# A change to a kernel

A Trainium2 kernel in raw Bass. Each change is traced through the code before it is run; then its result is given, and at the end why.

## The inputs

From the reference program:

~~~python
kernel_name = 'mk_prb_d1_jaxref_r4_610d8c'
~~~

The reference program's inputs, by name, type and shape:

~~~text
L0_attn_x: float32 [1, 2048, 512]
L0_attn_Wq: float32 [512, 512]
L0_attn_Wkv: float32 [512, 256]
L0_attn_Wo: float32 [512, 512]
L0_attn_bo: float32 [512]
L0_ffn_gate_W_packed: int32 [4096, 256]
L0_ffn_gate_scales: float32 [4096, 16]
L0_ffn_up_W_packed: int32 [4096, 256]
L0_ffn_up_scales: float32 [4096, 16]
L0_ffn_down_W_packed: int32 [512, 2048]
L0_ffn_down_scales: float32 [512, 128]
~~~

## The kernel

This version passes the check below. Parts that the changes do not touch are left out, as marked.

~~~python
import math
from collections import namedtuple
from contextlib import ExitStack
import numpy as np
import concourse.bass as bass
from concourse import mybir
F32 = mybir.dt.float32
F32R = mybir.dt.float32r
F16 = mybir.dt.float16
BF16 = mybir.dt.bfloat16
I32 = mybir.dt.int32
ALU = mybir.AluOpType
# ... lines 13 to 15 left out
P = 128
T, C = 2048, 512
HEADS, KVH, HD = 16, 4, 32
# ... lines 19 to 22 left out
KT = C // P
CH = 512
NCH = T // CH
TPC = CH // P
NT = T // P
# ... lines 28 to 33 left out
AUG = 8
# ... lines 35 to 45 left out
VPARTS = 4
TURN = 32
PSHIFT = 15 * math.log(2)
BLOCKS = [(TPC * c + i, m) for c in range(NCH) for i in range(TPC) for m in range(c + 1)]
NBLK = len(BLOCKS)
TILE_END = [sum(t <= tile for t, _ in BLOCKS) for tile in range(NT)]
# ... lines 52 to 54 left out
NPART = len(PARTS)
PART_OF = {n: PARTS.index((t, m // 2)) for n, (t, m) in enumerate(BLOCKS)}
# ... lines 57 to 64 left out
def row_block(t, j, low):
    a, count = j // (2 * TPC), part_columns(PARTS.index((t, j // (2 * TPC)))) // P
    return 2 * ROOM[t] + 4 * TPC * a + j % (2 * TPC) + (count if low else 0)
# ... lines 68 to 78 stand in the diff
    def put(table, at, what):
        at -= LEAD
        table[at if at >= 0 else at + SLOTS].append((int(at < 0), what))
# ... lines 82 to 85 left out
    for p, (t, a) in enumerate(PARTS):
        at = TILE_START[t] + t // TPC + PART_LAG[t // TPC][a]
        put(tables.part_at, at, p)
        put(tables.turn_at, at + TURN_LAG, p)
        if p in LAST_PART:
            put(tables.values_at, at + VALUES_LAG, t // 2)
            if t // 2 % 2:
                put(tables.copy_at, at + VALUES_LAG + 1, t // TPC)
    return tables
PLAN = plan()
DECODE_FROM = (8, 18, 28)
DECODE_AT = {s + step: (m, step) for m, s in enumerate(DECODE_FROM) for step in range(5)}
ROWS_HI_AT = {s + 5: m for m, s in enumerate(DECODE_FROM)}
# ... lines 99 to 106 stand in the diff
ROW_SUMS_AT, LAST_SUMS_AT = 3, 45
ADD_PARTS_AT, NORMALISE_AT, BIAS_AT = (5, 7, 9), 32, 11
OUTPUT_HI_AT, OUTPUT_LO_AT = 38, 39
# ... lines 110 to 126 left out
def build(nc, x, Wq, Wkv, Wo, bo, packed, scales, augq, augk, out):
    x_d = x.rearrange("b t c -> (b t) c")
    out_d = out.rearrange("b t c -> (b t) c")
    q_s = nc.dram_tensor("q_parts", [2, HEADS * HD, T], F32, kind="Internal").ap()
    k_s = nc.dram_tensor("k_parts", [2, KVH * HD, T], F32, kind="Internal").ap()
    v_s = nc.dram_tensor("v_parts", [KVH, P, NT, 4 * HD], F16, kind="Internal").ap()
    aug_s = nc.dram_tensor("aug_rows", [HEADS * AUG, T], F32, kind="Internal").ap()
    r_s = nc.dram_tensor("l_recips", [2, T], F32, kind="Internal").ap()
    o_s = nc.dram_tensor("o_heads", [2, HEADS, HD, T], F16, kind="Internal").ap()
    os_s = nc.dram_tensor("column_scales", [2, C], F32, kind="Internal").ap()
    w_s = nc.dram_tensor("wo_tops", [P], F32, kind="Internal").ap()
    with ExitStack() as ctx:
        def sb(name, shape, dt, c=ctx):
            return c.enter_context(nc.sbuf_tensor(name, shape, dt))
        def sem(name):
            return ctx.enter_context(nc.semaphore(name))
# ... lines 143 to 150 stand in the diff
        lacc = [sb(f"lacc{b}", [P, NT, NCH], F32) for b in range(2)]
        lsum = sb("lsum", [P, NT], F32)
        lrec = sb("lrec", [P, TURN], F32)
        lturn = sb("lturn", [P, TURN], F32)
        oscale = sb("oscale", [P, KT], F32)
        vscale = sb("vscale", [P, 1], F32)
        oback = sb("oback", [P, 1], F32)
# ... lines 158 to 164 left out
        rb_in = sem("rb_in")
        osum_done = sem("osum_done")
        on_done = sem("on_done")
        ohi_done = sem("ohi_done")
        olo_done = sem("olo_done")
        os_done = sem("os_done")
        os_out = sem("os_out")
        with ExitStack() as work:
            def tile(name, shape, dt):
                return sb(name, shape, dt, work)
            raw = [tile(f"raw{m}", [P, WORDS], I32) for m in range(3)]
            dec = tile("dec", [P, 2, WORDS], I32)
            wf = tile("wf", [P, 2 * WORDS], F32)
# ... lines 178 to 191 stand in the diff
            cur_done = sem("cur_done")
            wf_done = sem("wf_done")
            rowhi_done = sem("rowhi_done")
            rowlo_done = sem("rowlo_done")
            w_in = [sem(f"w_turned{m}") for m in range(3)]
            preamble(nc, locals())
# ... lines 198 to 205 stand in the diff
                       "exp_done", "r_out", "rb_in"))
    def row_sums(dve, h):
        dve.wait_ge(exp_done, after((h + 1) * NBLK))
# ... lines 209 to 219 left out
    def store_recips(sp, h):
        sp.wait_ge(rturn_done, h + 1)
        for b in range(P // TURN):
            sp.dma_start(r_s[h % 2].rearrange("(t b i) -> b t i", b=P // TURN, i=TURN)[b],
# ... lines 224 to 233 stand in the diff
            pool.wait_ge(o_out, 16 * VPARTS * NCH * (h + 1))
        else:
            pool.wait_ge(osum_done, (VPARTS - 1) * h + step)
# ... lines 237 to 245 stand in the diff
    def output_lo(pool, h):
        pool.wait_ge(ohi_done, h + 1)
        nc.gpsimd.tensor_tensor(onl[h % 2], o3[h % 2][:, 0, :], onh[h % 2], ALU.subtract).then_inc(olo_done, 1)
    return onh, onl, row_sums, store_recips, spread_recips, add_parts, normalise, output_hi, output_lo
def weight_steps(nc, e):
    packed, sc = e["packed"], e["sc"]
# ... lines 252 to 254 left out
    hi_rows = [t[:].bitcast(F16) for t in raw]
    HALVES = (1, 1, 2)
    def load_raw(sp, m, g):
        if m < 2:
            src = packed[m].rearrange("(g a p) w -> g p a w", a=2, p=P)[bass.ds(g, 1)]
# ... lines 260 to 262 left out
        for a in range(2):
            src = packed[2].rearrange("(k p) (g a w) -> g a p k w", p=P, a=2, w=GROUP // 4)[bass.ds(g, 1), a]
            sp.dma_start(raw[m][:].rearrange("p (a k w) -> p a k w", a=2, k=KT)[:, a],
                         src.rearrange("o p k w -> (o p) k w")).then_inc(raw_in[m], 16)
    def decode_step(dve, m, step, g, before):
# ... lines 268 to 280 left out
        if step >= 3:
# ... lines 282 to 286 left out
            codes = dec[:, b].bitcast(F16).rearrange("p (s j two) -> p s j two", j=BLOCK // 2, two=2)[:, :, :, 0]
            nc.vector.tensor_tensor(
                wf[:].rearrange("p (s j two) -> p s j two", j=BLOCK // 2, two=2)[:, :, :, b], codes,
                sc[m][:, bass.ds(g, 1), :].rearrange("p o s -> p (o s)").unsqueeze(2).broadcast_to([P, SB, BLOCK // 2]),
# ... lines 291 to 297 left out
    def turn_rows(sp, m, before, b, lo_row):
        for done, rows, dst in ((rowhi_done, hi_rows[m], wh[b]), (rowlo_done, lo_row, wl[b])):
            sp.wait_ge(done, before * 3 + m + 1)
            sp.dma_start_transpose(dst[:, m].rearrange("p a (k n) -> p (a k) n", n=P), rows).then_inc(w_in[m], 16)
    return load_raw, decode_step, rows_hi, rows_lo, turn_rows
def storing_steps(e):
    v_s, os_s, wh, acc, v_out, os_out = (e[n] for n in ("v_s", "os_s", "wh", "acc", "v_out", "os_out"))
    q_s, k_s, aug_s, qst, kst, p_out, q_in, k_in, k_last = (
        e[n] for n in ("q_s", "k_s", "aug_s", "qst", "kst", "p_out", "q_in", "k_in", "k_last"))
    vt = wh[1][:, 0:2].rearrange("p m a n -> p (m a n)").rearrange("p (j g a d) -> p j g a d", j=TPC, g=KVH, a=4)
    orows = acc[:, NT - 1, OROWS_AT:OROWS_AT + P]
# ... lines 309 to 312 left out
    def store_scales(sp):
        sp.dma_start(os_s.rearrange("r (k p) -> (r k) p", p=P), orows[0:2 * KT]).then_inc(os_out, 16)
    def first_head(sp, c):
        cols = slice(c * CH, (c + 1) * CH)
        sp.wait_ge(p_out[0], 32 * (c + 1))
# ... lines 318 to 323 stand in the diff
            sp.dma_start(qst[at:at + HD, c, :].bitcast(F32), q_s[part, 0:HD, cols]).then_inc(q_in[c], 16)
    return vt, orows, store_values, store_scales, first_head
# ... lines 326 to 333 stand in the diff
    k_in, q_in, p_out, v_out, cur_done = (e[n] for n in ("k_in", "q_in", "p_out", "v_out", "cur_done"))
    with ExitStack() as ctx:
        def sb(name, shape, dt):
# ... lines 337 to 342 stand in the diff
        augs = acc[:, 2 * TPC:2 * TPC + KT, :].rearrange("p k n -> p (k n)")
        augk_in = [t.rearrange("p (c n) -> p c n", n=CH) for t in (dec[:].rearrange("p a w -> p (a w)").bitcast(F32), wf[:])]
        wkv = xl[:, :, (NCH - 1) * CH:].bitcast(F32)
        xt = [[sb(f"xt{part}{i}", [P, KT, CH], F32R) for i in range(2)] for part in range(2)]
        wq = [sb(f"wq{part}", [P, KT, C], F32R) for part in range(2)]
        wkvs = [sb(f"wkvs{part}", [P, KT, 2 * KVH * HD], F32R)[:] for part in range(2)]
        ph = [o3[0][:, i, :].bitcast(F32R) for i in range(2)]
        pl = [o3[0][:, 2, :].bitcast(F32R), wl[1][:, 0].rearrange("p a n -> p (a n)").bitcast(F32R)]
        vsum = wh[1][:, 2].rearrange("p a n -> p (a n)").bitcast(F32)
        vt, orows, store_values, _, first_head = storing_steps(e)
        small, used = acc[:, NT - 1, :], [0]
        def table(*dims):
            size = int(np.prod(dims))
            at = small[:, used[0]:used[0] + size]
            used[0] += size
            return at.rearrange("p (a b) -> p a b", a=dims[0]) if len(dims) == 2 else at
# ... lines 359 to 388 left out
        pool_step = sem("pool_step")
# ... lines 390 to 431 left out
        with nc.Block() as block:
            @block.sync
            def _(sp):
# ... lines 435 to 444 left out
                for h in range(2):
                    rows = slice(h * TPC // 2, (h + 1) * TPC // 2)
# ... lines 447 to 463 left out
                for c in range(NCH):
                    cols = slice(c * CH, (c + 1) * CH)
                    if c + 2 < NCH:
                        load_x(c + 2)
                    for j in range(NPROJ):
                        n = NPROJ * c + j
                        dst = k_s if j == 0 else q_s
                        rows = slice(0, P) if j == 0 else slice((j - 1) * P, j * P)
                        sp.wait_ge(part_lo, n + 1)
                        sp.dma_start(dst[0, rows, cols], ph[n % 2].bitcast(F32)).then_inc(p_out[j], 16)
                        sp.dma_start(dst[1, rows, cols], pl[n % 2].bitcast(F32)).then_inc(p_out[j], 16)
# ... lines 475 to 478 left out
                        if (c, j) == (1, 0):
                            sp.wait_ge(augq_done, NCH)
                            sp.dma_start(aug_s, augs).then_inc(aug_out, 16)
# ... lines 482 to 489 left out
            def _(pool):
                def normalise(c):
                    pool.wait_ge(rs_done, c + 1)
                    for j in range(POOL_TILES, TPC):
                        last = nc.gpsimd.tensor_scalar(xin[c % 2][:, j, :], xin[c % 2][:, j, :], mv[:, j, 0:1],
# ... lines 495 to 505 stand in the diff
                nc.gpsimd.memset(qst[0:HD, :, :].bitcast(F32), 0.0).then_inc(cleared, 1)
                pool.wait_ge(kv_hi, 1)
# ... lines 508 to 514 left out
                nc.gpsimd.memset(kst[0:HD, :].bitcast(F32), 0.0).then_inc(cleared, 1)
                pool.wait_ge(augk_loaded, 32)
                pool.wait_ge(cleared, CLEARED)
                for c in range(NCH):
                    nc.gpsimd.tensor_scalar(kst[0:AUG, c * CH:(c + 1) * CH], augk_in[c // 2][0:AUG, c % 2], 1.0,
# ... lines 520 to 531 left out
            def _(pe):
# ... lines 533 to 575 left out
                for c in range(NCH):
# ... lines 577 to 589 left out
                    if c == NCH - 1:
                        pe.wait_ge(os_done, 1)
                        pe.wait_ge(xl_done, KT * NCH)
                        nc.tensor.transpose(turn[0][0:2 * KT, 0:P], oboth, ident[:]).then_inc(os_turned, 1)
                        turn_v(c)
            @block.scalar
            def _(act):
# ... lines 597 to 607 left out
                def values_hi(c):
# ... lines 609 to 613 left out
                    nc.scalar.activation(vt[:, :, :, 0, :], vps[:].rearrange("p (j g d) -> p j g d", j=TPC, g=KVH),
                                         ACT.Copy, scale=vscale[:, 0:1]).then_inc(v_hi, 1)
# ... lines 616 to 624 left out
                for k in range(KT):
                    act.wait_ge(xtlo_done, k + 1)
                    nc.scalar.activation(xh[:, k, 0:CH], first_ps[k][:], ACT.Copy, scale=XS).then_inc(xh_done, 1)
# ... lines 628 to 653 left out
            def _(dve):
# ... lines 655 to 721 left out
                def scale_tables():
                    rows = big[0].rearrange("p (g a) -> p g a", a=2)
# ... lines 724 to 734 left out
                    nc.vector.tensor_scalar(oboth[:, KT:].bitcast(I32), oscale[:].bitcast(I32), -1.0, float(254 << 23),
                                            ALU.mult, ALU.add).then_inc(os_done, 1)
                    nc.vector.tensor_copy(cur[0][:], tab[:, 0, :]).then_inc(cur_done, 1)
# ... lines 738 to 758 left out
                def value_scale():
# ... lines 760 to 765 left out
                    nc.vector.tensor_scalar(oback[:], vall, 1 / VS, None, ALU.mult).then_inc(vscale_done, 1)
# ... lines 767 to 805 left out
                values_lo(NCH - 1)
def main_loop(nc, e):
    q_s, k_s, v_s, aug_s, o_s, os_s, w_s, lacc = (
# ... lines 809 to 816 stand in the diff
        e[n] for n in ("Wo", "o_out", "on_out", "osum_done", "on_done", "ohi_done", "olo_done", "os_out", "lsum_done",
                       "exp_done"))
    k_in, k_last, v_in, q_in, p_out, v_out, cur_done, wf_done, rowlo_done, w_in = (
        e[n] for n in ("k_in", "k_last", "v_in", "q_in", "p_out", "v_out", "cur_done", "wf_done", "rowlo_done", "w_in"))
    with ExitStack() as ctx:
        def sb(name, shape, dt):
            return ctx.enter_context(nc.sbuf_tensor(name, shape, dt))
        def bank(name):
            return ctx.enter_context(nc.psum_tensor(name, [P, CH], F32))
        def sem(name):
            return ctx.enter_context(nc.semaphore(name))
        gl = [sb(f"gl{a}", [P, CH], F32) for a in range(2)]
# ... lines 829 to 844 stand in the diff
        s_ring = (s0_ps, s1_ps, s2_ps, s3_ps)
        y_ps = (s0_ps, s1_ps, o_ps, s2_ps, down_ps, gate_ps, up_ps, s3_ps)
        LAST = HEADS - 1
        column_inv, bias, bias_row = (o3[1][:, k, :] for k in range(3))
        lo_rows = [o[:, 1, :].bitcast(F16) for o in o3]
# ... lines 850 to 852 left out
        freed = [t[:].rearrange("p k t -> p (k t)") for t in (xh, xl)]
        quarters = [xh[:, :, k * CH:(k + 1) * CH] for k in range(NCH)]
# ... lines 855 to 857 left out
        pairs = ([t[0][:, 2] for t in (wh, wl)], [t[:].bitcast(F16).rearrange("p (g n) -> p g n", g=2) for t in raw[0:2]])
# ... lines 859 to 862 left out
        wmost, wleast, wtop, wbest, wscale, yback = (
            sc[0][:, k, 0:width] for k, width in enumerate((KVH, KVH, 1, 1, 1, 1)))
        wall = sc[1][:, 0:P // SB, :].rearrange("p a b -> p (a b)")
# ... lines 866 to 877 left out
        set_up = sem("set_up")
        block_done = sem("block_done")
# ... lines 880 to 882 left out
        turned = [sem(f"pair_turned{i}") for i in range(PH)]
# ... lines 884 to 903 left out
        base_done = sem("base_done")
        y_done = sem("y_done")
        y_read = sem("y_read")
# ... lines 907 to 913 stand in the diff
        def load_full(eng, c):
            cols = slice(c * CH, (c + 1) * CH)
            for part in range(2):
                for g0, g1 in ((0, 2), (2, FULL)) if c == 1 else ((0, FULL),):
                    dst = pairs[part][g0 // 2] if c == 1 else whole[c][part]
                    eng.dma_start(dst[:, 0:g1 - g0, :], o_s[part, g0 * REP:g1 * REP, :, cols]
                                  .rearrange("(g r) d t -> (r d) g t", r=REP)).then_inc(o_in[c], 16)
        def load_rest(eng, c):
            cols = slice(c * CH, (c + 1) * CH)
            for part in range(2):
                eng.dma_start(out_part(part, c, FULL)[0:(REP - 1) * HD], o_s[part, FULL * REP:LAST, :, cols]
                              .rearrange("r d t -> (r d) t")).then_inc(o_in[c], 16)
        def load_last(eng, part, src):
            for c in range(NCH):
                eng.dma_start(out_part(part, c, KVH - 1)[(REP - 1) * HD:], src[c * HD:(c + 1) * HD, :]
                              ).then_inc(last_in[c], 16)
        def load_x(eng, c):
            tiles = TPC // len(xr[c])
            for k, part in enumerate(xr[c]):
                at = c * CH + k * tiles * P
                eng.dma_start(part, x_d[at:at + tiles * P, :].rearrange("(j p) h -> p j h", p=P)).then_inc(x_back[c], 16)
        def loop(eng, body):
            body(-1, 1, range(SLOTS - LEAD, SLOTS))
            for i in range(HEADS):
                body(i, i % 2, range(SLOTS + 2))
        def items(table, i, s):
            return [(i + ahead, what) for ahead, what in table[s] if 0 <= i + ahead < HEADS]
        SEEDED = (gelu_done, prod_done, exp_done, oraw_done, plo_done, il_done, down_done, square_done)
        def since(base, k, ring):
            return base + max(k - ring + 1, 0)
        GU = 2 * NCH
        ND = NCH * TPC
        with nc.Block() as block:
            @block.sync
            def _(sp):
                def load_k(i):
                    sp.wait_ge(block_done, i * NBLK)
                    for part, at in ((0, HD), (0, 2 * HD), (1, 3 * HD)):
                        sp.dma_start(kst[at:at + HD, :].bitcast(F32), k_s[part, bass.ds(i // REP * HD, HD), :]
                                     ).then_inc(k_in, 16)
                def load_v(i):
                    sp.wait_ge(values_done, i * UNITS)
                    for part in range(2):
                        sp.dma_start(vst[:, :, part * HD:(part + 1) * HD],
# ... lines 958 to 967 stand in the diff
                store_values(sp, NCH - 1)
                store_scales(sp)
# ... lines 970 to 974 left out
                def turn(h, p):
# ... lines 976 to 981 left out
                    at = row_block(t, 2 * TPC * a, False)
                    sp.dma_start_transpose(pt[:, at:at + 2 * count, :], pair[n % PH][:, 0:2 * count * P]
                                           ).then_inc(turned[n % PH], 16)
                def body(i, par, slots):
                    for s in slots:
# ... lines 987 to 990 left out
                        if s == LOAD_V_AT and i and i % REP == 0:
# ... lines 992 to 998 left out
                                gather_o(h, c)
                        if i and s == STORE_RECIPS_AT:
# ... lines 1001 to 1009 stand in the diff
                                m = TURN_ROWS_AT[s]
                                sp.wait_ge((gate_done, up_done, down_done)[m], after(i * ND) if m == 2 else i * GU)
                                turn_rows(sp, m, i + 1, 1 - par, lo_rows[1 - par])
                            if s in LOAD_RAW_AT and i + 2 < HEADS:
# ... lines 1014 to 1016 left out
                        if i == LAST:
                            if s == LOAD_EARLY_AT:
                                load_early()
                            if s == LOAD_FULL_AT:
                                sp.wait_ge(gate_done, LAST * GU + GU // 2)
                                sp.wait_ge(up_done, LAST * GU + GU // 2)
                                sp.wait_ge(on_out, 32 * (HEADS - REP))
# ... lines 1024 to 1031 left out
                def first_raw():
# ... lines 1033 to 1035 left out
                    sp.wait_ge(os_out, 16)
                    for row, src in ((column_inv, os_s[1]), (bias, bo)):
                        sp.dma_start(row, src.rearrange("(o n) -> o n", o=1).broadcast_to([P, C])).then_inc(bias_in, 16)
                def gather_o(h, c):
# ... lines 1040 to 1044 left out
                    for part in range(VPARTS):
                        sp.dma_start(o3[h % 2][c * HD:(c + 1) * HD, part, :],
                                     oraw[part * HD:(part + 1) * HD, :]).then_inc(o_out, 16)
# ... lines 1048 to 1051 left out
                def load_early():
                    sp.wait_ge(wf_done, 6 * HEADS)
                    sp.wait_ge(rowlo_done, 3 * HEADS)
                    for turned in w_in:
                        sp.wait_ge(turned, 16 * W_DMAS * HEADS)
                    for g in range(KVH):
                        sp.dma_start(wo[g], Wo.rearrange("(r g d) n -> g r d n", r=REP, g=KVH)[g]).then_inc(wo_in, 16)
                    sp.dma_start(column, os_s[0].rearrange("(o n) -> o n", o=1).broadcast_to([P, C])).then_inc(column_in, 16)
                def spread_tops():
# ... lines 1061 to 1063 left out
                    sp.dma_start(wall, w_s.rearrange("(o n) -> o n", o=1).broadcast_to([P, P])).then_inc(wall_in, 16)
# ... lines 1065 to 1070 left out
                sp.wait_ge(olo_done, HEADS)
                load_last(sp, 1, onl[LAST % 2])
                for n in range(NT):
                    sp.wait_ge(y_read, n + 1)
                    sp.dma_start(out_d[n * P:(n + 1) * P, :], acc[:, n, :]).then_inc(out_done, 16)
# ... lines 1076 to 1078 left out
            def _(pe):
# ... lines 1080 to 1096 left out
                def body(i, par, slots):
                    def mlp(s, half):
# ... lines 1099 to 1106 left out
                        for q in range(6 * part + 3 * half, 6 * part + 3 * half + 3):
# ... lines 1108 to 1113 left out
                            rhs = (xh, xh, xl)[term][:, k, w * CH:(w + 1) * CH]
# ... lines 1115 to 1117 left out
                    def block(h, n):
                        t, m = BLOCKS[n]
                        c, i4, g = t // TPC, t % TPC, h * NBLK + n
                        if n == 0:
                            pe.wait_ge(k_in, K_FIRST + h // REP * 48)
# ... lines 1123 to 1133 stand in the diff
                        if u == 0:
                            pe.wait_ge(v_in, (h // REP + 1) * 32)
                        for n in range(max(last - PH + 1, 0), last + 1):
                            pe.wait_ge(turned[n % PH], 16 * (n // PH + 1))
                        if u % 2 == 0:
                            pe.wait_ge(oraw_done, after(h * NCH + u // 2))
                        todo = []
                        for j in range(2 * u + 2):
                            for low, of in ((False, 0), (False, 1), (True, 0)):
                                at = row_block(2 * u + 1, j, low)
                                first = row_block(2 * u, j, low) if j <= 2 * u else at
# ... lines 1145 to 1151 stand in the diff
                            mm = nc.tensor.matmul(dst if tok else dst.rearrange("p (a n) -> p a n", a=2), lhs, rhs,
                                                  start=k < VPARTS, stop=k + VPARTS >= len(todo), skip_group_check=True)
                        mm.then_inc(values_done, 1)
# ... lines 1155 to 1165 left out
                def project(n, groups):
                    c, t = n // TPC, n % TPC
                    for g in groups:
                        for q, (part, rhs) in enumerate(((0, woh), (0, wol), (1, woh))):
                            mm = nc.tensor.matmul(y_ps[n % len(y_ps)][:], out_part(part, c, g)[:, t * P:(t + 1) * P],
                                                  rhs[:, g, :], start=(g == 0 and q == 0), stop=(g == KVH - 1 and q == 2))
                    if KVH - 1 in groups:
                        mm.then_inc(y_done, 1)
                pe.wait_ge(set_up, 6)
                pe.wait_ge(square_done, after(0))
                loop(pe, body)
                first, last = range(KVH - 1), range(KVH - 1, KVH)
                pe.wait_ge(wo_lo, KVH)
                pe.wait_ge(o_in[0], 16 * FULL_DMAS[0])
                pe.wait_ge(exp_done, after(HEADS * NBLK))
                project(0, first)
                project(1, first)
                pe.wait_ge(gelu_done, after(HEADS * GU))
                pe.wait_ge(prod_done, after(HEADS * GU))
                for t in range(TPC):
                    for half in range(2):
                        down(HEADS * NCH - 1, t, half, (down_ps, gate_ps, up_ps, s3_ps)[t])
                pe.wait_ge(oraw_done, after(HEADS * NCH))
# ... lines 1189 to 1191 left out
                for t in range(TPC):
                    pe.wait_ge(acc_done, after((HEADS * NCH - 1) * TPC + t + 1))
# ... lines 1194 to 1202 left out
            def _(act):
                def body(i, par, slots):
# ... lines 1205 to 1215 left out
                    def exp(h, n):
                        t, m = BLOCKS[n]
                        p, cols = h * NPART + PART_OF[n], columns(t, m)
                        act.wait_ge(shift_done, h * NT + t + 1)
                        if p >= PR:
                            act.wait_ge(plo_done, after(p + 1 - PR))
                        if n == 0 and h >= 2:
                            act.wait_ge(lsum_done, h - 1)
                        at = m % 2 * CH
# ... lines 1225 to 1227 left out
                    def part_hi(h, p):
                        n, cols = h * NPART + p, part_columns(p)
                        act.wait_ge(exp_done, after(h * NBLK + max(k for k in PART_OF if PART_OF[k] == p) + 1))
                        if n >= PH:
                            act.wait_ge(turned[n % PH], 16 * (n // PH))
                        nc.scalar.activation(pair[n % PH][:, 0:cols], p32[n % PR][:, 0:cols], ACT.Copy).then_inc(phi_done, 1)
                    def o_copy(h, c):
                        act.wait_ge(values_done, h * UNITS + 2 * c + 2)
                        if h * NCH + c:
                            act.wait_ge(o_out, (h * NCH + c) * 16 * VPARTS)
# ... lines 1238 to 1257 left out
                def wo_high(g):
                    if g == 0:
                        act.wait_ge(wscale_done, 1)
                        act.wait_ge(gate_done, LAST * GU)
                        act.wait_ge(up_done, LAST * GU)
                    nc.scalar.activation(woh[:, g, :], wo[g], ACT.Copy, scale=wscale).then_inc(wo_hi, 1)
                act.wait_ge(set_up, 6)
                loop(act, body)
                act.wait_ge(on_out, 32 * LAST)
                for c in range(2):
                    load_rest(act, c)
                act.wait_ge(il_done, after(HEADS * GU))
                load_x(act, 1)
                act.wait_ge(up_done, HEADS * GU)
# ... lines 1272 to 1274 left out
                act.wait_ge(ohi_done, HEADS)
                load_last(act, 0, onh[LAST % 2])
                act.wait_ge(values_done, HEADS * UNITS)
# ... lines 1278 to 1282 left out
            def _(dve):
                def accumulate(n, bank):
                    dve.wait_ge(down_done, after(n + 1))
                    dve.wait_ge(acc_done, after(n))
                    before = acc[:, n % NT, :] if n >= NT else bias_row
                    nc.vector.tensor_tensor(acc[:, n % NT, :], bank[:], before, ALU.add).then_inc(acc_done, 1)
                def body(i, par, slots):
                    nxt = (i + 1) % HEADS
# ... lines 1291 to 1313 left out
                    def best(h, n):
                        t, m = BLOCKS[n]
                        c, tile, cols = t // TPC, h * NT + t, columns(t, m)
                        bank = s_ring[n % len(s_ring)]
                        dve.wait_ge(block_done, h * NBLK + n + 1)
                        if m == 0 and tile >= 2:
                            dve.wait_ge(shift_done, tile - 1)
                        if m < c:
                            nc.vector.tensor_reduce(mxp[t % 2][:, m:m + 1], bank[:, 0:cols], AX.X, ALU.max).then_inc(red_done, 1)
# ... lines 1323 to 1326 left out
                    def negate(h, n):
# ... lines 1328 to 1331 left out
                        dve.wait_ge(red_done, h * NBLK + n + 1)
# ... lines 1333 to 1337 left out
                        if tile >= len(shift):
                            before = tile - len(shift)
                            dve.wait_ge(exp_done, after(before // NT * NBLK + TILE_END[before % NT]))
# ... lines 1341 to 1386 left out
                def wo_max(g):
                    dve.wait_ge(wo_in, 16 * KVH)
                    if g == 0:
                        dve.wait_ge(wf_done, 6 * HEADS)
# ... lines 1391 to 1397 left out
                def wo_scale():
# ... lines 1399 to 1408 left out
                    nc.vector.tensor_scalar(yback, wbest, oback[:, 0:1], 1 / OS, ALU.mult, ALU.mult).then_inc(wstep, 1)
# ... lines 1410 to 1416 left out
                def scale_sums(c):
                    part = acc[:, c * TPC:(c + 1) * TPC, :]
                    dve.wait_ge(acc_done, after((HEADS - 1) * NT + (c + 1) * TPC))
                    if c == 0:
                        dve.wait_ge(column_in, 16)
                    nc.vector.tensor_tensor(part, part, column.unsqueeze(1).broadcast_to([P, TPC, C]), ALU.mult
                                            ).then_inc(scaled, 1)
                def add_x(c):
                    dve.wait_ge(scaled, c + 1)
                    dve.wait_ge(x_back[c], 16 * len(xr[c]))
                    tiles = TPC // len(xr[c])
                    for k, x in enumerate(xr[c]):
# ... lines 1429 to 1441 stand in the diff
                for t in range(TPC):
                    accumulate((HEADS * NCH - 1) * TPC + t, (down_ps, gate_ps, up_ps, s3_ps)[t])
# ... lines 1444 to 1446 left out
                for n in range(NT):
# ... lines 1448 to 1451 left out
                    nc.vector.scalar_tensor_tensor(acc[:, n, :], y_ps[n % len(y_ps)][:], yback, acc[:, n, :],
                                                   ALU.mult, ALU.add).then_inc(y_read, 1)
            @block.gpsimd
            def _(pool):
                def body(i, par, slots):
                    def part_lo(h, p):
                        n, cols = h * NPART + p, part_columns(p)
                        pool.wait_ge(phi_done, n + 1)
                        nc.gpsimd.tensor_tensor(pair[n % PH][:, cols:2 * cols], p32[n % PR][:, 0:cols],
                                                pair[n % PH][:, 0:cols], ALU.subtract).then_inc(plo_done, 1)
# ... lines 1462 to 1468 left out
                    for s in slots:
# ... lines 1470 to 1486 left out
                        if s in ROWS_LO_AT and i < LAST:
                            m = ROWS_LO_AT[s]
                            if i:
                                pool.wait_ge(osum_done, (VPARTS - 1) * i)
# ... lines 1491 to 1503 left out
def _alibi_rows():
    start = 2.0 ** (-2.0 ** (-(np.log2(HEADS) - 3.0)))
    pos = np.arange(T, dtype=np.float64)
    rows = np.zeros((HEADS, AUG, T))
# ... lines 1508 to 1513 left out
        rows[i, 2], rows[i, 3] = hi, lo
        rows[i, 4] = _round12(a)
        rows[i, 5] = a - rows[i, 4]
        rows[i, 6] = _round12(c)
        rows[i, 7] = c - rows[i, 6]
# ... lines 1519 to 1540 left out
~~~

## The check

Each version is built for the chip and then run in the instruction-level simulator with its race detector on. The run must end, and the outputs must be finite and agree with the reference within bounds. A version can fail by a data race, a semaphore race, a deadlock, NaN or inf, wrong values, a read of memory that it has not written, or a refusal by the build. The simulator fills memory that was never written with NaN and refuses most reads of bytes that still belong to an earlier tile.

## Change 1, to the kernel above

~~~diff
--- before.py
+++ after.py
@@ -68,11 +68,11 @@
 def units_in_room(t):
     near = [ROOM[t] < ROOM[o % NT] + o % NT + 1 and ROOM[o % NT] < ROOM[t] + t + 1 for o in range(t - NT, t // 2 * 2)]
     return [o // 2 for o, hit in zip(range(t - NT, t // 2 * 2), near) if hit]
-LEAD = 6
+LEAD = 8
 TILE_START = tuple(range(4)) + (4, 6, 8, 10) + (12, 16, 19, 23) + (26, 31, 36, 41)
 EXP_LAG = ((1,), (1, 1), (1, 1, 2), (1, 1, 2, 3))
 PART_LAG = ((2,), (2,), (2, 3), (2, 3))
-TURN_LAG, VALUES_LAG = 2, 6
+TURN_LAG, VALUES_LAG = 2, 8
 Plan = namedtuple("Plan", "block_at exp_at part_at turn_at values_at copy_at")
 def plan():
     tables = Plan(*([[] for _ in range(SLOTS + 2)] for _ in Plan._fields))
@@ -99,8 +99,8 @@
 ROWS_LO_AT = {s + 6: m for m, s in enumerate(DECODE_FROM)}
 TURN_ROWS_AT = {s + 8: m for m, s in enumerate(DECODE_FROM)}
 LOAD_RAW_AT = {s + 11: m for m, s in enumerate(DECODE_FROM)}
-LOAD_Q_AT = {2: 0, 9: 1, 21: 2, 40: 3}
-LOAD_K_AT, LOAD_V_AT = 39, 0
+LOAD_Q_AT = {0: (0, 2), 6: (0, 3), 20: (1, 0), 37: (1, 1)}
+LOAD_K_AT, LOAD_V_AT = 37, 0
 GATHER_AT = {1: 3, 7: 0, 15: 1, 30: 2}
 STORE_RECIPS_AT, SPREAD_RECIPS_AT, STORE_ON_AT = 5, 11, 42
 LOAD_EARLY_AT, LOAD_FULL_AT, SPREAD_TOPS_AT, LOAD_X_AT = 12, 25, 27, 41
@@ -143,8 +143,7 @@
         xh = sb("xh", [P, KT, T], F16)
         xl = sb("xl", [P, KT, T], F16)
         acc = sb("acc", [P, NT, C], F32)
-        ident = sb("ident", [P, P], F32)
-        mask_ts = sb("mask_ts", [P, P], BF16)
+        mask_row = sb("mask_row", [P, CH], BF16)
         sc = [sb(f"sc{m}", [P, NG, SB], F32) for m in range(3)]
         tab = sb("tab", [P, NG, 6], F32)
         o3 = [sb(f"o3_{b}", [P, VPARTS, CH], F32) for b in range(2)]
@@ -178,14 +177,14 @@
             wh = [tile(f"wh{b}", [P, 3, 2, C], F16) for b in range(2)]
             wl = [tile(f"wl{b}", [P, 3, 2, C], F16) for b in range(2)]
             cur = [tile(f"cur{b}", [P, 6], F32) for b in range(2)]
-            qst = tile("qst", [P, NCH, CH], F32R)
+            qst = tile("qst", [P, 2, CH], F32R)
             kst = tile("kst", [P, T], F32R)
             vst = tile("vst", [P, NT, 2 * HD], F16)
             raw_in = [sem(f"raw_in{m}") for m in range(3)]
             k_in = sem("k_in")
             k_last = sem("k_last")
             v_in = sem("v_in")
-            q_in = [sem(f"q_in{c}") for c in range(NCH)]
+            q_in = [sem(f"q_in{c}") for c in range(2)]
             p_out = [sem(f"p_out{j}") for j in range(1 + KVH)]
             v_out = sem("v_out")
             dec_step = sem("dec_step")
@@ -198,8 +197,9 @@
             main_loop(nc, locals())
 def after(signals):
     return signals + 1
-def output_steps(nc, e, rb):
+def output_steps(nc, e):
     o3, lacc, lsum, lrec, lturn, r_s = (e[n] for n in ("o3", "lacc", "lsum", "lrec", "lturn", "r_s"))
+    rb = [o[:, 2:4, CH // 2:] for o in o3]
     onh, onl = ([o[:, part, 0:CH // 2].bitcast(F16) for o in o3] for part in (2, 3))
     o_out, on_out, recip_done, rturn_done, lsum_done, osum_done, on_done, ohi_done, olo_done, exp_done, r_out, rb_in = (
         e[n] for n in ("o_out", "on_out", "recip_done", "rturn_done", "lsum_done", "osum_done", "on_done", "ohi_done", "olo_done",
@@ -224,10 +224,11 @@
                          lturn[b * TURN:b * TURN + NT, :]).then_inc(r_out, 16)
     def spread_recips(sp, h):
         sp.wait_ge(r_out, 16 * (P // TURN) * (h + 1))
-        if h:
-            sp.wait_ge(on_done, h)
-        sp.dma_start(rb[:], r_s[h % 2].rearrange("(c o t) -> c o t", o=1, t=CH).broadcast_to([NCH, HD, CH])
-                     ).then_inc(rb_in, 16)
+        sp.wait_ge(osum_done, (VPARTS - 1) * (h + 1))
+        for c in range(NCH):
+            sp.dma_start(rb[h % 2][c * HD:(c + 1) * HD],
+                         r_s[h % 2, c * CH:(c + 1) * CH].rearrange("(o a t) -> o a t", o=1, a=2).broadcast_to([HD, 2, CH // 2])
+                         ).then_inc(rb_in, 16)
     def add_parts(pool, h, step):
         o = o3[h % 2]
         if step == 0:
@@ -237,9 +238,9 @@
         nc.gpsimd.tensor_tensor(o[:, 0, :], o[:, 0, :], o[:, step + 1, :], ALU.add).then_inc(osum_done, 1)
     def normalise(pool, h):
         on = o3[h % 2][:, 0, :]
-        pool.wait_ge(rb_in, 16 * (h + 1))
+        pool.wait_ge(rb_in, 16 * NCH * (h + 1))
         pool.wait_ge(osum_done, (VPARTS - 1) * (h + 1))
-        nc.gpsimd.tensor_tensor(on, on, rb[:], ALU.mult).then_inc(on_done, 1)
+        nc.gpsimd.tensor_tensor(on.rearrange("p (a t) -> p a t", a=2), on.rearrange("p (a t) -> p a t", a=2), rb[h % 2], ALU.mult).then_inc(on_done, 1)
     def output_hi(act, h):
         act.wait_ge(on_done, h + 1)
         nc.scalar.activation(onh[h % 2], o3[h % 2][:, 0, :], ACT.Copy).then_inc(ohi_done, 1)
@@ -318,6 +319,8 @@
         for part, at in ((0, HD), (0, 2 * HD), (1, 3 * HD)):
             sp.dma_start(kst[at:at + HD, cols].bitcast(F32), k_s[part, 0:HD, cols]
                          ).then_inc(k_in if c < NCH - 1 else k_last, 16)
+        if c >= 2:
+            return
         sp.wait_ge(p_out[1], 32 * (c + 1))
         sp.dma_start(qst[0:AUG, c, :].bitcast(F32), aug_s[0:AUG, cols]).then_inc(q_in[c], 16)
         for part, at in ((0, HD), (1, 2 * HD), (0, 3 * HD)):
@@ -326,8 +329,8 @@
 def preamble(nc, e):
     (x_d, Wq, Wkv, scales, augq, augk, q_s, k_s, v_s, aug_s) = (
         e[n] for n in ("x_d", "Wq", "Wkv", "scales", "augq", "augk", "q_s", "k_s", "v_s", "aug_s"))
-    xh, xl, acc, ident, mask_ts, sc, tab, oscale, vscale, oback, os_s, os_done, os_out = (
-        e[n] for n in ("xh", "xl", "acc", "ident", "mask_ts", "sc", "tab", "oscale", "vscale",
+    xh, xl, acc, mask_row, sc, tab, oscale, vscale, oback, os_s, os_done, os_out = (
+        e[n] for n in ("xh", "xl", "acc", "mask_row", "sc", "tab", "oscale", "vscale",
                        "oback", "os_s", "os_done", "os_out"))
     dec, wf, wh, wl, cur, qst, kst, o3 = (
         e[n] for n in ("dec", "wf", "wh", "wl", "cur", "qst", "kst", "o3"))
@@ -337,6 +340,7 @@
             return ctx.enter_context(nc.sbuf_tensor(name, shape, dt))
         def sem(name):
             return ctx.enter_context(nc.semaphore(name))
+        ident = sb("ident", [P, P], F32)
         xin = [acc[:, i * TPC:(i + 1) * TPC, :] for i in range(2)]
         wqn = acc[:, 2 * TPC:2 * TPC + KT, :]
         sraw = [acc[:, 2 * TPC + KT + m, :] for m in range(3)]
@@ -495,11 +499,11 @@
                                                        rs[:, j:j + 1], ALU.subtract, ALU.mult)
                     last.then_inc(xn_rest, 1)
                 nc.gpsimd.memset(ident[:], 0.0).then_inc(pool_step, 1)
-                nc.gpsimd.memset(mask_ts[:], 0.0).then_inc(pool_step, 1)
+                nc.gpsimd.memset(mask_row[:], 0.0).then_inc(pool_step, 1)
                 pool.wait_ge(pool_step, 2)
                 nc.gpsimd.affine_select(out=ident[:], in_=ident[:], compare_op=ALU.not_equal, fill=1.0, base=0,
                                         pattern=[[-1, P]], channel_multiplier=1).then_inc(ident_done, 1)
-                nc.gpsimd.affine_select(out=mask_ts[:], in_=mask_ts[:], compare_op=ALU.is_ge, fill=-1e30, base=0,
+                nc.gpsimd.affine_select(out=mask_row[:, CH - P:], in_=mask_row[:, CH - P:], compare_op=ALU.is_ge, fill=-1e30, base=0,
                                         pattern=[[-1, P]], channel_multiplier=1).then_inc(pool_step, 1)
                 nc.gpsimd.memset(vt[:, :, :, 1, :], 1.0).then_inc(vt_filled, 1)
                 nc.gpsimd.memset(vt[:, :, :, 3, :], 0.0).then_inc(vt_filled, 1)
@@ -809,8 +813,8 @@
         e[n] for n in ("q_s", "k_s", "v_s", "aug_s", "o_s", "os_s", "w_s", "lacc"))
     lrec = e["lrec"]
     x_d, out_d, bo, raw, dec, wf, sc = (e[n] for n in ("x_d", "out_d", "bo", "raw", "dec", "wf", "sc"))
-    xh, xl, acc, mask_ts, tab, oback = (
-        e[n] for n in ("xh", "xl", "acc", "mask_ts", "tab", "oback"))
+    xh, xl, acc, mask_row, tab, oback = (
+        e[n] for n in ("xh", "xl", "acc", "mask_row", "tab", "oback"))
     wh, wl, cur, qst, kst, vst, o3 = (
         e[n] for n in ("wh", "wl", "cur", "qst", "kst", "vst", "o3"))
     Wo, o_out, on_out, osum_done, on_done, ohi_done, olo_done, os_out, lsum_done, exp_done = (
@@ -829,16 +833,13 @@
         prod = [sb(f"prod{a}", [P, CH], F32) for a in range(2)]
         ih = [sb(f"ih{b}", [P, 2, CH], F16) for b in range(2)]
         il = [sb(f"il{b}", [P, 2, CH], F16) for b in range(2)]
-        rb = sb("rb", [P, CH], F32)
-        PR, PH = 2, 3
+        PR, PH = 3, 4
         p32 = [sb(f"p32_{i}", [P, 2 * CH], F32) for i in range(PR)]
         pair = [sb(f"pair{i}", [P, 4 * CH], F16) for i in range(PH)]
         pt = sb("pt", [P, 2 * RING, P], F16)
-        zeros = sb("zeros", [P, HD], F16)
         mxp = [sb(f"mxp{i}", [P, NCH], F32) for i in range(2)]
         mxt = [sb(f"mxt{i}", [P, 1], F32) for i in range(2)]
         shift = [sb(f"shift{i}", [P, 1], F32) for i in range(4)]
-        mask_row = sb("mask_row", [P, CH], BF16)
         oraw = sb("oraw", [P, CH], F32)
         gate_ps, up_ps, down_ps, o_ps, s0_ps, s1_ps, s2_ps, s3_ps = (
             bank(n) for n in ("gate_ps", "up_ps", "down_ps", "o_ps", "s0_ps", "s1_ps", "s2_ps", "s3_ps"))
@@ -907,7 +908,7 @@
         out_done = sem("out_done")
         load_raw, decode_step, rows_hi, rows_lo, turn_rows = weight_steps(nc, e)
         (onh, onl, row_sums, store_recips, spread_recips, add_parts, normalise, output_hi, output_lo
-         ) = output_steps(nc, e, rb)
+         ) = output_steps(nc, e)
         _, _, store_values, store_scales, first_head = storing_steps(e)
         FULL = KVH - 1
         FULL_DMAS = (2, 4, 2, 2)
@@ -958,10 +959,11 @@
                                      v_s[i // REP, :, :, 2 * part * HD:(2 * part + 1) * HD]).then_inc(v_in, 16)
                 def load_q(i, c):
                     cols = slice(c * CH, (c + 1) * CH)
-                    sp.wait_ge(block_done, (i - 1) * NBLK + TILE_END[c * TPC + TPC - 1])
-                    sp.dma_start(qst[0:AUG, c, :].bitcast(F32), aug_s[bass.ds(i * AUG, AUG), cols]).then_inc(q_in[c], 16)
+                    h, b = i - (c < 2), c % 2
+                    sp.wait_ge(block_done, h * NBLK + TILE_END[(c + 2) % NCH * TPC + TPC - 1])
+                    sp.dma_start(qst[0:AUG, b, :].bitcast(F32), aug_s[bass.ds(i * AUG, AUG), cols]).then_inc(q_in[b], 16)
                     for part, at in ((0, HD), (1, 2 * HD), (0, 3 * HD)):
-                        sp.dma_start(qst[at:at + HD, c, :].bitcast(F32), q_s[part, bass.ds(i * HD, HD), cols]).then_inc(q_in[c], 16)
+                        sp.dma_start(qst[at:at + HD, b, :].bitcast(F32), q_s[part, bass.ds(i * HD, HD), cols]).then_inc(q_in[b], 16)
                 for seeded in SEEDED:
                     sp.sem_inc(seeded, 1)
                 turn_rows(sp, 2, 0, 0, acc[:, 2 * TPC + KT + 2, :].bitcast(F16))
@@ -1001,9 +1003,10 @@
                             store_recips(sp, i - 1)
                         if i and s == SPREAD_RECIPS_AT:
                             spread_recips(sp, i - 1)
+                        for ahead, c in [LOAD_Q_AT[s]] if s in LOAD_Q_AT else ():
+                            if i + ahead < HEADS:
+                                load_q(i + ahead, c)
                         if i < LAST:
-                            if s in LOAD_Q_AT:
-                                load_q(i + 1, LOAD_Q_AT[s])
                             if s == LOAD_K_AT and (i + 1) % REP == 0:
                                 load_k(i + 1)
                             if s in TURN_ROWS_AT:
@@ -1123,11 +1126,11 @@
                         if h == 0 and m == NCH - 1:
                             pe.wait_ge(k_last, 48)
                         if i4 == 0 and m == 0:
-                            pe.wait_ge(q_in[c], (h + 1) * 64)
+                            pe.wait_ge(q_in[c % 2], (2 * h + c // 2 + 1) * 64)
                         if g >= len(s_ring):
                             pe.wait_ge(exp_done, after(g + 1 - len(s_ring)))
                         cols = columns(t, m)
-                        nc.tensor.matmul(s_ring[n % len(s_ring)][:, 0:cols], qst[:, c, i4 * P:(i4 + 1) * P],
+                        nc.tensor.matmul(s_ring[n % len(s_ring)][:, 0:cols], qst[:, c % 2, i4 * P:(i4 + 1) * P],
                                          kst[:, m * CH:m * CH + cols], start=True, stop=True).then_inc(block_done, 1)
                     def values(h, u):
                         last = h * NPART + LAST_PART[u]
@@ -1145,7 +1148,7 @@
                                 rows = pt[:, first:at + 1:at - first, :] if first < at else pt[:, at, :]
                                 todo.append((vst[:, j, of * HD:(of + 1) * HD], rows, 0 if first < at else P))
                                 if u == 0 and len(todo) == VPARTS - 1:
-                                    todo.append((zeros[:], rows, 0))
+                                    todo.append((mask_row[:, 0:HD].bitcast(F16), rows, 0))
                         for k, (lhs, rhs, tok) in enumerate(todo):
                             g = k % VPARTS
                             dst = o_ps[g * HD:(g + 1) * HD, u % 2 * 2 * P + tok:(u % 2 + 1) * 2 * P]
@@ -1429,13 +1432,10 @@
                         part = acc[:, c * TPC + k * tiles:c * TPC + (k + 1) * tiles, :]
                         last = nc.vector.tensor_tensor(part, part, x, ALU.add)
                     last.then_inc(base_done, 1)
-                nc.vector.memset(zeros[:], 0.0).then_inc(set_up, 1)
                 for b in range(2):
                     nc.vector.memset(lacc[b][:], 0.0).then_inc(set_up, 1)
-                nc.vector.memset(mask_row[:, 0:CH - P], 0.0).then_inc(set_up, 1)
-                nc.vector.tensor_copy(mask_row[:, CH - P:], mask_ts[:]).then_inc(set_up, 1)
                 nc.vector.memset(lrec[:], 0.0).then_inc(set_up, 1)
-                dve.wait_ge(set_up, 6)
+                dve.wait_ge(set_up, 3)
                 loop(dve, body)
                 scale_sums(0)
                 add_x(0)
~~~

### Trace

1. The diff, hunk by hunk:
 - `LEAD` 6 to 8, `VALUES_LAG` 6 to 8: the slot tables.
 - `LOAD_Q_AT` becomes slot to (ahead, c); `LOAD_K_AT` 39 to 37.
 - `ident` and `mask_ts` leave the outer scope; `mask_row` [128, 512] bf16 enters it.
 - `qst` shrinks from 4 to 2 column blocks, `q_in` from 4 semaphores to 2.
 - `output_steps` loses its argument `rb`; `rb` becomes `o[:, 2:4, CH // 2:]` of `o3`.
 - `spread_recips` waits for `osum_done` and issues 4 DMAs, each +16 on `rb_in`.
 - `normalise` waits for 64 per head, with 3-D operands.
 - `first_head` returns before its q loads for c >= 2.
 - `preamble` unpacks `mask_row` and allocates `ident` itself.
 - Pool fills `mask_row` instead of `mask_ts`.
 - `main_loop` unpacks `mask_row`; `rb`, `zeros` and the inner `mask_row` go; `PR, PH` 2, 3 to 3, 4.
 - `load_q`, its call and the PE's `q_in` wait follow the two-slot ring.
 - The zero operand of `values` becomes `mask_row[:, 0:HD].bitcast(F16)`.
 - Vector loses three `set_up` increments; its own wait goes from 6 to 3.

2. Slot tables. `plan()` subtracts `LEAD` and wraps negative slots, and `loop` runs `body(-1, 1, range(SLOTS - LEAD, SLOTS))`, so the two agree on 8. `SLOTS` itself is left out, so the late end of the table cannot be counted here. Whether slot 37 falls inside the lead-in also depends on that number. This stays unverified and is not evidence either way.

3. Space in the main phase, per partition. Removed: `ident` 512, `mask_ts` 256, two `qst` blocks 4096, `rb` 2048, `zeros` 64. Sum 6976 bytes. Added: one `p32` of 2 x 512 x 4 = 4096 and one `pair` of 4 x 512 x 2 = 4096, together 8192; `mask_row` only moves. Growth is 1216 bytes. Several sizes, such as `RING`, are left out, so the total cannot be formed. The preamble drops 4096 for `qst` and 256 for `mask_ts` and gains 1024 for `mask_row`, so it shrinks.

4. `mask_row` contents. Pool does `memset(mask_row[:], 0.0)` with +1 on `pool_step`, waits `pool_step` 2 (the `ident` memset being the other increment), then selects on `mask_row[:, CH - P:]`, +1 again. Columns 0 to 383 stay 0 and 384 to 511 hold the triangle, the same picture that the removed memset and copy built. The sums match the old ones. Columns 0 to 31 are bf16 zeros, and zero bits read as fp16 are zero, so `mask_row[:, 0:HD].bitcast(F16)` is a legal [128, 32] stationary operand in SBUF. This closes on `nc.gpsimd.memset(mask_row[:], 0.0)`.

5. `ident`. The printed readers are Pool's `affine_select` and `nc.tensor.transpose(turn[0][0:2 * KT, 0:P], oboth, ident[:])`, both inside `preamble`, where the new `ident = sb(...)` stands. The printed unpacking of `main_loop` never named it. It closes.

6. `q_in` ring. `first_head` gives 4 DMAs of 16 = 64 for c = 0 and 1. At h = 0, c = 0 the PE waits `q_in[0]` for (0 + 0 + 1) * 64 = 64. At c = 2 it waits 128, met by `load_q(0, 2)`. At h = 1, c = 0 it waits (2 + 0 + 1) * 64 = 192, met by `load_q(1, 0)`. At h = 15, c = 3 it waits (30 + 1 + 1) * 64 = 2048 on `q_in[1]`, which is 32 loads of 64. Counts agree.

7. Overwrite of `qst`. `load_q(0, 2)` has h = 0, b = 0 and waits `block_done` for `TILE_END[3]` = 4, the end of c = 0. `load_q(1, 0)` has h = 0 and waits `TILE_END[(0 + 2) * 4 + 3]` = 4 + 8 + 12 = 24, the end of c = 2. The old reader has finished each time. Does `load_q(0, 2)` know that `q_s` is written, since the removed c >= 2 part also held `sp.wait_ge(p_out[1], 32 * (c + 1))`? `main_loop` unpacks `p_out`, but its waits are left out. This stays open, and step 9 bears on whether that load is ever reached.

8. `rb` inside `o3`. Parts 2 and 3, columns 256 to 511, become the reciprocal rows. `add_parts` reads parts 1, 2 and 3, and the new wait `osum_done >= 3 * (h + 1)` puts the DMAs after all three adds. `onh` and `onl` use columns 0 to 255 of parts 2 and 3, so they are disjoint. The source [32, 2, 256] matches `rb[h % 2][c * HD:(c + 1) * HD]`. `normalise` waits 16 * 4 * (h + 1), equal to four DMAs per head, so the full count means all landed, as the Trainium skill's DMA page states. It closes on that wait.

9. `set_up`. In the old code the Vector block raised it by: `zeros` 1, `lacc` 2, `mask_row` memset 1, `mask_row` copy 1, `lrec` 1, which is 6, and `dve.wait_ge(set_up, 6)` took exactly all. After the diff there are `nc.vector.memset(lacc[b][:], 0.0).then_inc(set_up, 1)` twice and `nc.vector.memset(lrec[:], 0.0).then_inc(set_up, 1)` once: 3. Vector now waits 3 and goes on. Who else waits? The PE block has `pe.wait_ge(set_up, 6)` before `loop(pe, body)`, and the ACT block has `act.wait_ge(set_up, 6)` before its loop. No hunk touches either line. Is there another source of `set_up`? None is printed, and the old six increments already fill the old count; lines the change does not touch cannot have been given three more.

10. Following the consequence. `set_up` stops at 3, so PE and ACT stop before their first loop instruction. The PE never issues a score matmul, so `block_done` stays 0. Vector's `best(h, n)` stands at `dve.wait_ge(block_done, h * NBLK + n + 1)` for the first block. SP's `load_q(0, 2)` stands at `block_done >= 4`. Pool's `part_lo` needs `phi_done`, which ACT raises. Nothing among these can raise `set_up`: the three memsets are already done. The open question of step 7 is therefore never reached, because that load sits behind `block_done`.

11. Remaining places. `PR` = 3 and `PH` = 4 are used through `len`-like expressions: `turned` has `PH` semaphores, `p >= PR` and `n >= PH` shift with them. Nothing in them can release the waits in step 9.

12. Weighing. The certain fault is in `set_up`: two unchanged waits for 6 against three increments, on every schedule, at the head of the main loop. Only a space refusal from the 1216 bytes of growth, or something in unseen lines of the preamble, could come earlier, and no printed line shows either. The forecast is a hang with PE and ACT waiting on `set_up`.

Verdict before the run: it deadlocks (chance of passing: 2 in 100).

### Result

The version deadlocked.

~~~text
DeadlockException: Deadlock detected!
simulate(): machine quiescent with 23 timeline(s) still parked — deadlock:
  core 0 I-1226: parked on SemWait { wait: SyncWait { sync_type: semaphore, id: 203, ant_name: Some("plo_done"), wait_mode: sem_ge_imm, wait_value: Some(2), wait_reg: None }, receive_overhead_ns: 0 }
  core 0 I-15123: parked on SemWait { wait: SyncWait { sync_type: semaphore, id: 193, ant_name: Some("set_up"), wait_mode: sem_ge_imm, wait_value: Some(6), wait_reg: None }, receive_overhead_ns: 4 }
  core 0 I-19212: parked on SemWait { wait: SyncWait { sync_type: semaphore, id: 194, ant_name: Some("block_done"), wait_mode: sem_ge_imm, wait_value: Some(1), wait_reg: None }, receive_overhead_ns: 7 }
  core 0 I-24771: parked on SemWait { wait: SyncWait { sync_type: semaphore, id: 202, ant_name: Some("phi_done"), wait_mode: sem_ge_imm, wait_value: Some(1), wait_reg: None }, receive_overhead_ns: 35 }
[cut]
~~~

## Trying a fix

Step 9 found this fault: I-15123 is parked on `set_up` with value 6 while three increments remain, and `block_done` 1, `phi_done` 1 and `plo_done` 2 follow from it. The list is cut. Both unchanged waits, PE's and ACT's, have to ask for 3.

~~~diff
--- before.py
+++ after.py
@@ -1175,5 +1175,5 @@
                     if KVH - 1 in groups:
                         mm.then_inc(y_done, 1)
-                pe.wait_ge(set_up, 6)
+                pe.wait_ge(set_up, 3)
                 pe.wait_ge(square_done, after(0))
                 loop(pe, body)
@@ -1265,5 +1265,5 @@
                         act.wait_ge(up_done, LAST * GU)
                     nc.scalar.activation(woh[:, g, :], wo[g], ACT.Copy, scale=wscale).then_inc(wo_hi, 1)
-                act.wait_ge(set_up, 6)
+                act.wait_ge(set_up, 3)
                 loop(act, body)
                 act.wait_ge(on_out, 32 * LAST)
~~~

Two `lacc` memsets and the `lrec` memset supply exactly 3, so all three printed waits are met and still cover every remaining increment. The main loop now runs for the first time with the new slots, the `q_in` ring and `rb` in `o3`. The open risks are the write of `q_s` before `load_q(0, 2)`, left-out waits tied to `PH`, and a left-out `set_up` wait. The counts of the ring and of `rb_in` agree, so a pass is expected. Chance of passing: 86 in 100.

The patched version passed the check.

The run confirms that 3 closes the deadlock and that the ring, the slots and `rb` in `o3` pass together; it tests none of these alone, and the patched version was not run on a chip. The patch cures the fault: PE and ACT still wait for all three remaining memsets. It gives up no part of the change and adds no order. No other printed wait on `set_up` needs mending.

## Why change 1 failed

The deciding rule comes from the code: a `wait_ge` threshold must not exceed the increments that remain. Before the change six increments existed, so the waits of all three engines could be met. A chip would hang too, because the Trainium skill's page on debugging hangs names an unsatisfiable semaphore wait as a cause of kernel hangs (not run).

The trace in hindsight. The forecast before the first run was right, and step 9 decided it.

Step 10 is false in one detail: "SP's `load_q(0, 2)` stands at `block_done >= 4`". That load is at slot 0 of body 0. The first turn falls at 0 + 0 + 2 + 2 - 8 = -4, in the lead-in, so SP likely parks there on `plo_done` at 2 = `after(1)`, as I-1226 shows; the turn's own wait is left out.

The patched version's pass settles, for the simulator, the doubts left open in steps 2 and 7: the slot tables and the lost `p_out[1]` wait. These rested on left-out lines.

To carry over. When a change removes set-up instructions that increment a semaphore, recount the remaining increments and compare them with the wait on every engine, not only the wait beside the removed lines.
